# A change to a kernel

A Trainium2 kernel in raw Bass. Each change is traced through the code before it is run; then its result is given, and at the end why.

## The inputs

From the reference program:

~~~python
kernel_name = 'mk_perceiver_d2_seqx_r4_f1c90a'
~~~

The reference program's inputs, by name, type and shape:

~~~text
x: float32 [8, 64, 512]
ctx_1024: float32 [8, 1601, 256]
mask_BxS2_bf1: bool [8, 1601]
L0_xattn_Wq: float32 [512, 512]
L0_xattn_bq: float32 [512]
L0_xattn_Wk: float32 [256, 512]
L0_xattn_bk: float32 [512]
L0_xattn_Wv: float32 [256, 512]
L0_xattn_bv: float32 [512]
L0_xattn_Wkv_dca: float32 [256, 1024]
L0_xattn_bkv_dca: float32 [1024]
L0_xattn_qn_w: float32 [32]
L0_xattn_qn_b: float32 [32]
L0_xattn_kn_w: float32 [32]
L0_xattn_kn_b: float32 [32]
L0_xattn_kn_dca_w: float32 [32]
L0_xattn_kn_dca_b: float32 [32]
L0_xattn_Wo: float32 [512, 512]
L0_xattn_bo: float32 [512]
L0_attn_W_Q: float32 [16, 128, 512]
L0_attn_W_K: float32 [16, 128, 512]
L0_attn_W_V: float32 [16, 128, 512]
L0_attn_W_O: float32 [16, 512, 128]
L0_ffn_gate_w: float32 [8, 512]
L0_ffn_w_up: float32 [1408, 512]
L0_ffn_w_gate: float32 [1408, 512]
L0_ffn_w_down: float32 [512, 1408]
L0_ffn_up_A: float32 [8, 16, 512]
L0_ffn_up_B: float32 [8, 1408, 16]
L0_ffn_gate_A: float32 [8, 16, 512]
L0_ffn_gate_B: float32 [8, 1408, 16]
L0_ffn_down_A: float32 [8, 16, 1408]
L0_ffn_down_B: float32 [8, 512, 16]
L1_xattn_Wq: float32 [512, 2048]
L1_xattn_Wk: float32 [256, 1024]
L1_xattn_Wv: float32 [256, 1024]
L1_xattn_Wo: float32 [2048, 512]
L1_attn_w_qkv: float32 [2560, 512]
L1_attn_w_o: float32 [512, 2048]
L1_ffn_w_up: float32 [1024, 512]
L1_ffn_w_down: float32 [512, 1024]
~~~

## The kernel

This version passes the check below. Parts that the changes do not touch are left out, as marked.

~~~python
from contextlib import ExitStack
import numpy as np
import concourse.bass as bass
import concourse.mybir as mybir
F32 = mybir.dt.float32
F32R = mybir.dt.float32r
BF16 = mybir.dt.bfloat16
U8 = mybir.dt.uint8
U32 = mybir.dt.uint32
ALU = mybir.AluOpType
ACT = mybir.ActivationFunctionType
AX = mybir.AxisListType
P = 128
B, S, D = 8, 64, 512
# ... lines 15 to 17 left out
CC = DKV // P
# ... lines 19 to 24 left out
class Stage:
    held = []
    def __init__(self, nc, name):
        self.nc, self.name, self.stack = nc, name, ExitStack()
# ... lines 29 to 32 left out
    def sb(self, name, shape, dt=F32):
        return self.stack.enter_context(self.nc.sbuf_tensor(f"{self.name}_{name}", shape, dt))
    def psum(self):
        return self.stack.enter_context(self.nc.psum_tensor(f"{self.name}_ps", [P, 8, BANK], F32))
    def sem(self, name):
        Stage.held.append(self.nc.alloc_semaphore(f"{self.name}_{name}"))
        return Stage.held[-1]
class Bank:
    def __init__(self, st, ps, index, uses):
        self.at, self.uses = ps[:, index, :], uses
        self.full, self.free = st.sem(f"full{index}"), st.sem(f"free{index}")
# ... lines 44 to 46 left out
    def wait_full(self, eng, step, use):
        eng.wait_ge(self.full, self.uses * step + use + 1)
        return self.at
    def wait_copied(self, eng, step, use):
        eng.wait_ge(self.free, self.uses * step + use + 2)
class Schedule:
    def __init__(self, steps):
        self.steps, self.part, self.place, self.counts = steps, None, {}, {}
    def begin(self, part):
        self.part = part
    def add(self, name, bank):
# ... lines 58 to 74 left out
class Link:
    def __init__(self, st, name):
        self.sem, self.n = st.sem(name), 0
    def __call__(self, eng, ins):
        ins.then_inc(self.sem, 1)
        self.n += 1
        eng.wait_ge(self.sem, self.n)
# ... lines 82 to 85 left out
class NormTranspose:
    def __init__(self, st, c, ps, banks=(0, 1), transposed=True, apart=False):
        self.c, self.ps, self.banks, self.transposed, self.apart = c, ps, banks, transposed, apart
        self.stats = st.sb("ln_stats", [P, T, 6])
        self.meanvar = st.sb("ln_meanvar", [P, T, 2])
        self.rstd = st.sb("ln_rstd", [P, T])
        self.stats_done = st.sem("ln_stats_done")
        self.meanvar_done = st.sem("ln_meanvar_done")
        self.rstd_done = st.sem("ln_rstd_done")
        self.xn_done = st.sem("ln_xn_done")
        self.flipped = st.sem("ln_flipped")
        self.xT_done = st.sem("ln_xT_done")
# ... lines 98 to 143 left out
class NormSplit(NormTranspose):
    def __init__(self, st, c, ps, banks, xT, apart=False):
        super().__init__(st, c, ps, banks, apart=apart)
        self.xT, self.x_hi, self.x_done = xT, st.sem("ln_x_hi"), st.sem("ln_x_done")
    def turned(self, t):
        src = self.ps[:, self.banks[t], :]
# ... lines 150 to 190 left out
def load_x(nc, c, x):
    with Stage(nc, "load") as st:
        loaded = st.sem("loaded")
# ... lines 194 to 212 left out
class SmallSoftmax:
    def __init__(self, st, scale, mask, groups=T, keys=P):
        self.scale, self.mask, self.groups, self.keys = scale, mask, groups, keys
        self.logits = [st.sb(f"logits{i}", [P, groups, keys]) for i in range(2)]
        self.probs = [st.sb(f"probs{i}", [P, groups, keys]) for i in range(2)]
        self.rowmax = st.sb("rowmax", [P, 2, groups])
        self.rowsum = st.sb("rowsum", [P, 2, groups])
        self.scores_ready = st.sem("scores_ready")
        self.masked = st.sem("masked")
        self.max_done = st.sem("max_done")
        self.shifted = st.sem("shifted")
        self.exp_done = st.sem("exp_done")
        self.sum_done = st.sem("sum_done")
        self.inverse_done = st.sem("inverse_done")
        self.probs_ready = st.sem("probs_ready")
        self.probs_flipped = st.sem("probs_flipped")
# ... lines 229 to 279 left out
        ps = st.psum()
# ... lines 281 to 298 left out
def x0_queries_and_side_keys(nc, c, d, ps, qT, wkv, bk, kn, ctxT, load_context):
    with Stage(nc, "x0a") as st:
        ln = NormTranspose(st, c, ps)
        exact = st.sb("exact", [P, CC, 2, 2, 8 * HD0])
        wq = st.sb("wq", [P, DC, D])
# ... lines 304 to 328 left out
        vec = Link(st, "vec")
# ... lines 330 to 349 left out
        with nc.Block() as block:
            @block.sync
            def _(sp):
                def load(sem, dst, src):
                    sp.dma_start(dst, src).then_inc(sem, 16)
# ... lines 355 to 398 left out
            def _(v):
# ... lines 400 to 431 left out
                weights = [(s, k) for s in range(2) for k in range(CC + 1)]
# ... lines 433 to 585 left out
def x0_main_attention(nc, c, d, ps, qT, wkv, bk, kn, ctxT, y, load_context, y_loaded, load_output, wo, bo, wo_loaded):
    with Stage(nc, "x0b") as st:
# ... lines 588 to 610 left out
        ones = st.sb("ones", [P, 32])
# ... lines 612 to 667 left out
        shifted, exp_done, summed, pv_done = st.sem("shifted"), st.sem("exp_done"), st.sem("summed"), st.sem("pv_done")
# ... lines 669 to 681 left out
        def steps(before, step):
            for e in BEFORE:
                before(e)
            for seq in range(B):
                part = "first" if seq == 0 else "last" if seq == B - 1 else "body"
                for n in range(LAST if part == "last" else TILES):
                    step(part, seq, n)
# ... lines 689 to 1137 left out
HA, HDA = 16, 128
def self_attention_0(nc, c, d):
    with Stage(nc, "a0") as st:
        ps = st.psum()
        wn = [[st.sb(f"wn{u}{k}", [P, D]) for k in range(3)] for u in range(2)]
# ... lines 1143 to 1167 left out
        def window(h, text):
            return [(h + {"W": 1, "N": -1, "F": -1, "V": -1, "O": -2}.get(w[0], 0), w[0], int(w[1:] or 0))
                    for w in text.split()]
        EVEN = "W0 P0 N W1 W2 P1 O F S V G"
        ODD = "W0 P0 N W1 P1 P2 P3 W2 O F S V G"
        STEPS = HA // 2 - 2
# ... lines 1174 to 1181 left out
        for part in ("prologue", "body", "last"):
# ... lines 1183 to 1194 left out
        def wait_full(eng, part, i, name):
            bank, n = sched.find(part, i, name)
            eng.wait_ge(full[bank], n + 1)
            return ps[:, bank, :], free[bank]
        def wait_copied(eng, part, i, name):
            bank, n = sched.find(part, i, name)
            eng.wait_ge(free[bank], n + 2)
        def steps(eng, body):
            body("prologue", 0, 0)
            with eng.Fori(0, STEPS) as i:
                body("body", i, 2 * i + 2)
            body("last", STEPS, HA - 2)
# ... lines 1207 to 1391 left out
HT = HF // P
ALPHA = 2.0
class FirstWeights:
    def __init__(self, st, d):
        self.d = d
        self.wn = [[st.sb(f"wn{u}{k}", [P, D]) for k in range(2)] for u in range(2)]
        self.bn = [[st.sb(f"bn{u}{k}", [P, P]) for k in range(2)] for u in range(2)]
        self.adn = [st.sb(f"adn{u}", [P, P]) for u in range(2)]
        self.wdn = [st.sb(f"wdn{u}", [P, DC, P]) for u in range(2)]
        self.xT = [st.sb(f"xT{i}", [P, DC, B * S], F32R) for i in ("hi", "lo")]
        self.loaded = [st.sem(f"loaded{u}") for u in range(2)]
        self.loaded_d = [st.sem(f"loaded_d{u}") for u in range(2)]
        self.x_hi, self.x_done = st.sem("x_hi"), st.sem("x_done")
    def load(self, sp, u, m):
        d, rows = self.d, bass.ds(m * P, P)
        for k, w in enumerate((d["L0_ffn_w_up"], d["L0_ffn_w_gate"])):
            sp.dma_start(self.wn[u][k][:, :], w[rows, :]).then_inc(self.loaded[u], 16)
        sp.dma_start(self.adn[u][:, :], d["L0_ffn_down_A"][:, :, rows].rearrange("e r h -> (e r) h")
                     ).then_inc(self.loaded[u], 16)
        for k, w in enumerate((d["L0_ffn_up_B"], d["L0_ffn_gate_B"])):
            sp.dma_start(self.bn[u][k][:, :].rearrange("p (e r) -> p e r", e=E),
                         w[:, rows, :].rearrange("e p r -> p e r")).then_inc(self.loaded[u], 16)
# ... lines 1414 to 1418 left out
        ps = st.psum()
# ... lines 1420 to 1427 left out
def ffn_routing(nc, c, d, ps, cb, mk, a0, ad, bdT, first):
    with Stage(nc, "fr") as st:
# ... lines 1430 to 1445 left out
        loaded, loaded_b = st.sem("loaded"), st.sem("loaded_b")
        vec = Link(st, "vec")
# ... lines 1448 to 1454 left out
        with nc.Block() as block:
            @block.sync
            def _(sp):
                for dst, src in ((gw[:, :], d["L0_ffn_gate_w"]), (pick[:, :, :], c.tables["pick"]), (expert[:, :], c.tables["expert"]),
                                 (an[0][:, :], d["L0_ffn_up_A"].rearrange("e r d -> (e r) d")),
                                 (an[1][:, :], d["L0_ffn_gate_A"].rearrange("e r d -> (e r) d"))):
                    sp.dma_start(dst, src).then_inc(loaded, 16)
# ... lines 1462 to 1472 left out
            def _(pe):
                pe.wait_ge(loaded, 80)
# ... lines 1475 to 1533 left out
            def _(v):
# ... lines 1535 to 1553 left out
                v.tensor_tensor(gates, gates, spread(gmax[:, :], S), ALU.subtract).then_inc(exp_in, 1)
# ... lines 1555 to 1557 left out
                v.tensor_tensor(gates, gates, spread(gsum[:, :], S), ALU.mult).then_inc(gates_ready, 1)
                v.wait_ge(loaded, 80)
# ... lines 1560 to 1573 left out
def ffn_hidden(nc, c, d, ps, cb, mk, a0, ad, bdT, first_weights):
    with Stage(nc, "fh") as st:
        split_pair = lambda name, shape: [st.sb(f"{name}{i}", shape, F32R) for i in ("hi", "lo")]
        wn, bn, adn, wdn = first_weights.wn, first_weights.bn, first_weights.adn, first_weights.wdn
        xT, x_hi, x_done = first_weights.xT, first_weights.x_hi, first_weights.x_done
        loaded, loaded_d = first_weights.loaded, first_weights.loaded_d
# ... lines 1580 to 1588 left out
        low = [st.sb(f"low{s}", [P, B * S]) for s in range(2)]
# ... lines 1590 to 1603 left out
        U, G, LOW = ps[:, 2, :], ps[:, 3, :], (ps[:, 4, :], ps[:, 5, :])
        def window(off, text):
            return [(off + {"W": 1, "w": 1, "L": 1, "l": 1, "A": -1}.get(w[0], 0), w[0], int(w[1:] or 0))
                    for w in text.split()]
        TILE = "U0 G0 W0 W1 w0 w1 U1 G1 A0 A1 L l D d"
        STEPS = (HT - 3) // 2
# ... lines 1610 to 1617 left out
        for part in ("prologue", "body", "last"):
# ... lines 1619 to 1628 left out
        def wait_full(eng, part, i, name):
            bank, n = sched.find(part, i, name)
            eng.wait_ge(full[bank], n + 1)
            return ps[:, bank, :], free[bank]
        def wait_copied(eng, part, i, name):
            bank, n = sched.find(part, i, name)
            eng.wait_ge(free[bank], n + 2)
        def steps(eng, body):
            body("prologue", 0, -1)
            with eng.Fori(0, STEPS) as i:
                body("body", i, 2 * i + 1)
            body("last", STEPS, HT - 2)
        def nth_of_parity(part, i, off):
            return (i if part != "prologue" else -1) + (off + 1) // 2
        with nc.Block() as block:
# ... lines 1644 to 1657 left out
            def _(pe):
# ... lines 1659 to 1661 left out
                def body(part, i, first):
                    for off, op, k in plan(part):
                        u, h = (off + 1) % 2, first + off
                        nth = nth_of_parity(part, i, off)
                        if op in "WLD":
                            out, done = wait_free(pe, part, i, (off, op, k))
                            if op == "W" and k == 0:
                                pe.wait_ge(loaded[u], 80 * nth + 80)
# ... lines 1670 to 1701 left out
                for t in range(T):
                    bank = ps[:, (2, 3, 6, 7)[t], :]
                    cols = slice(t * P, (t + 1) * P)
# ... lines 1705 to 1709 left out
                    pe.matmul(bank, low[0][:, cols], bdT[:, :], start=False, stop=True).then_inc(projected, 1)
# ... lines 1711 to 1718 left out
                def body(part, i, first):
                    for off, op, k in plan(part):
                        u, h = (off + 1) % 2, first + off
                        if op in "wld":
                            src, done = wait_full(act, part, i, (off, op.upper(), k))
                        if op == "w":
                            act.activation(wT[u][k][0][:, :], src, ACT.Copy).then_inc(w_hi, 1)
                        if op == "l":
                            act.activation(adT[u][:, :], src[:, 2 * P:3 * P], ACT.Copy).then_inc(w_hi, 1)
                            act.activation(bT[u][0][:, :], src[:, 0:2 * P], ACT.Copy).then_inc(w_hi, 1)
                            if part == "prologue" and h == 0:
                                high_inputs()
                        if op == "d":
                            act.activation(wdT[0][:, bass.ds(h, 1), :].rearrange("p a n -> p (a n)"), src, ACT.Copy
                                           ).then_inc(wd_hi, 1)
                        if op == "U":
                            act.wait_ge(u_ready, 2 * h + k + 1)
                            act.wait_ge(prod_done, 2 * h + k + 1)
                            act.activation(silu[k], U, ACT.Silu).then_inc(silu_done, 1)
                steps(act, body)
            @block.gpsimd
            def _(g_):
                def body(part, i, first):
                    for off, op, k in plan(part):
                        u, h = (off + 1) % 2, first + off
                        if op == "G" and k == 1:
                            hi, lo = (a[:, bass.ds(h, 1), :].rearrange("p a n -> p (a n)") for a in mixed)
                            g_.wait_ge(both_done, h + 1)
                            g_.sem_inc(apart, 1)
                            g_.tensor_copy(hi, both[u][:, :]).then_inc(mixed_hi, 1)
                            g_.wait_ge(mixed_hi, h + 1)
                            g_.sem_inc(apart, 1)
                            split(g_, hi, lo, both[u][:, :]).then_inc(mixed_done, 1)
                steps(g_, body)
            @block.vector
            def _(v):
# ... lines 1755 to 1762 left out
                def body(part, i, first):
                    for off, op, k in plan(part):
# ... lines 1765 to 1781 left out
                        if op == "G":
                            v.wait_ge(silu_done, 2 * h + k + 3)
                            v.wait_ge(g_ready, 2 * h + k + 1)
                            v.tensor_tensor(prod[k], silu[k], G, ALU.mult).then_inc(prod_done, 1)
                            v.wait_ge(prod_done, 2 * h + k + 3)
                            v.tensor_tensor(ch[u][k], prod[k], cb[k][:, :], ALU.mult).then_inc(ch_done, 1)
# ... lines 1788 to 1800 left out
                v.tensor_tensor(low[0][:, :], low[0][:, :], low[1][:, :], ALU.add).then_inc(low_done, 1)
# ... lines 1802 to 1809 left out
OUT_PAIR = 2
# ... lines 1811 to 1813 left out
        ps = st.psum()
# ... lines 1815 to 1829 left out
def x1_queries(nc, c, d, ps, qz, wkT, mask8, load_context, mask_loaded):
    PARTS = H1 // 2
    with Stage(nc, "x1a") as st:
        wq = st.sb("wq", [P, DC, H1 * HD1])
# ... lines 1834 to 1840 left out
        part = lambda i: slice(i * H1 * HD1 // PARTS, (i + 1) * H1 * HD1 // PARTS)
        flips = [Bank(st, ps, 2 + i, 0) for i in range(2)]
        q_banks = [Bank(st, ps, 4 + i, 0) for i in range(2)]
        with nc.Block() as block:
# ... lines 1845 to 1860 left out
            def _(g):
                ln.gpsimd(g)
                g.wait_ge(w_hi, 1)
                split(g, w2[0][:, :, part(0)], w2[1][:, :, part(0)], wq[:, :, part(0)]).then_inc(first_done, 1)
# ... lines 1865 to 1889 left out
            def _(act):
                for bank in (*flips, *q_banks):
                    act.sem_inc(bank.free, 1)
                def high(i):
                    act.wait_ge(wq_loaded[i], 16)
                    act.activation(w2[0][:, :, part(i)], wq[:, :, part(i)], ACT.Copy).then_inc(w_hi, 1)
# ... lines 1896 to 1908 left out
            def _(v):
                ln.vector(v)
                ln.vector_low(v)
                for i in range(1, PARTS):
                    v.wait_ge(w_hi, i + 1)
                    split(v, w2[0][:, :, part(i)], w2[1][:, :, part(i)], wq[:, :, part(i)]).then_inc(w_done, 1)
def x1_attention(nc, c, d, ps, qz, wkT, y, mask8, load_context, y_loaded, mask_loaded):
    with Stage(nc, "x1b") as st:
# ... lines 1917 to 1925 left out
        py = st.sb("py", [P, CC, COLS])
# ... lines 1927 to 1966 left out
        shifted, exp_done, summed = st.sem("shifted"), st.sem("exp_done"), st.sem("summed")
# ... lines 1968 to 1978 left out
        def steps(eng, step):
            for n in range(TILES):
                step("first", 0, 0, n)
            with eng.Fori(0, (B - 2) // 2) as i:
                for par in range(2):
                    for n in range(TILES):
                        step("body", 2 * i + (1 + par), 1 - par, n)
            for n in range(TILES + 22):
                step("last", B - 1, (B - 1) % 2, n)
        with nc.Block() as block:
# ... lines 1989 to 2006 left out
            def _(pe):
# ... lines 2008 to 2031 left out
                def make_output(i, tiles=range(T)):
# ... lines 2033 to 2039 left out
                    last = i == H1 // OUT_PAIR - 1
# ... lines 2041 to 2049 left out
                def step(part, seq, par, n):
# ... lines 2051 to 2060 left out
                    if f is not None:
                        pe.wait_ge(summed, (KT - 1) * (2 * seq + f + 1))
                        pe.wait_ge(rowmax_done, 2 * B if part == "last" and f == 1 else 2 * seq + f + 2)
# ... lines 2064 to 2130 left out
            def _(g_):
                def step(part, seq, par, n):
                    t = lagged(part, n, LAG_SUB)
                    if t is not None and t % KT:
# ... lines 2135 to 2137 left out
                        if kt == 1:
                            g_.wait_ge(sum_flipped, 2 * seq + t // KT + 1)
                            old = ring[0:m, key_slot(par, t - 1, LIFE), :]
                        else:
                            g_.wait_ge(summed, (KT - 1) * (2 * seq + t // KT) + (kt - 1))
                        g_.wait_ge(exp_done, TILES * seq + (t + 1))
                        g_.sem_inc(apart, 1)
                        g_.tensor_tensor(total[half][0:m, :], old, src, ALU.add).then_inc(summed, 1)
                    kt = n - SPLIT_FROM
                    if 0 <= kt < KT:
                        m = size(kt)
                        hi, lo = (a[0:m, kt, :] for a in yv)
                        g_.wait_ge(yv_hi, KT * seq + (kt + 1))
                        split(g_, hi, lo, y[0:m, kt, :]).then_inc(yv_done, 1)
                    if part == "last" and n == FIRST_AT:
                        g_.wait_ge(w_hi, 1)
                        split(g_, *w2[0], wo[0]).then_inc(w_first, 1)
                steps(g_, step)
            @block.vector
            def _(v):
                v.wait_ge(mask_loaded, 2 * B * 16)
                v.tensor_scalar(mask_rows[0:KT * B, :], mask8[:, :], 1.0, BIG, ALU.subtract, ALU.mult).then_inc(mask_ready, 1)
# ... lines 2160 to 2167 left out
                def step(part, seq, par, n):
# ... lines 2169 to 2179 left out
                    if t is not None:
# ... lines 2181 to 2185 left out
                        v.tensor_tensor(slot, slot, ps[0:m, M_BANK, :], ALU.subtract).then_inc(shifted, 1)
                    f = half_at(part, n, 28)
                    if f is not None:
                        inv = inverse[:, f % 2, :]
                        v.wait_ge(sum_flipped, 2 * seq + f + 3)
                        v.tensor_reduce(inv, four(ps[:, X_BANK, :]), AX.X, ALU.add).then_inc(rowsum_done, 1)
# ... lines 2192 to 2199 left out
                    if n < TILES and n % KT:
# ... lines 2201 to 2211 left out
                        v.scalar_tensor_tensor(run[half][0:m, :], ps[0:m, S_BANK + n % 2, :], keymask[0:m, kt:kt + 1],
                                               old, ALU.add, ALU.max).then_inc(max_done, 1)
                    f = half_at(part, n, 13)
                    if f is not None:
                        v.wait_ge(max_flipped, 2 * seq + f + 1)
                        v.tensor_reduce(rowmax[:, f % 2, :], four(ps[:, X_BANK, :]), AX.X, ALU.max).then_inc(rowmax_done, 1)
                    f = half_at(part, n, 30)
                    if f is not None:
                        v.wait_ge(sum_spread, 2 * seq + f + 1)
                        v.wait_ge(out_full, 2 * seq + f + 1)
                        for ch in range(CC):
                            v.wait_ge(out_kept, 2 * (2 * seq + f) + (ch + 1))
                            v.tensor_tensor(py[:, ch, :], out_sb[:, ch, :], ps[:, X_BANK, :], ALU.mult).then_inc(normed, 1)
# ... lines 2225 to 2238 left out
            def _(act):
# ... lines 2240 to 2255 left out
                def step(part, seq, par, n):
# ... lines 2257 to 2281 left out
                    if n < TILES:
# ... lines 2283 to 2287 left out
                        if old is not None:
                            act.wait_ge(p_done, TILES * seq + (old + 1))
                            act.wait_ge(summed, (KT - 1) * (2 * seq + old // KT) + max(old % KT, 1))
# ... lines 2291 to 2315 left out
                    if part == "last" and n == W_AT:
                        high_weights(0)
                    if part == "last" and n == Z_AT:
                        act.wait_ge(out_done, 2 * B + 1)
                        high_rows(0)
                    if part == "last" and n == NEXT_AT:
                        high_rows(1)
                        high_weights(1)
                steps(act, step)
                act.wait_ge(out_done, 2 * B + 2)
                for i in range(2, H1 // OUT_PAIR):
                    act.wait_ge(used, i - 1)
                    high_rows(i)
# ... lines 2329 to 2335 stand in the diff
        wn = [st.sb(f"wn{u}", [P, D]) for u in range(2)]
        won = [st.sb(f"won{u}", [P, DC, P]) for u in range(2)]
# ... lines 2338 to 2372 left out
        def window(off, text):
            return [(off + {"W": 1, "Q": 1, "A": 1, "F": -1, "V": -1, "O": -2}.get(w[0], 0), w[0], int(w[1:] or 0))
                    for w in text.split()]
        HEAD = "W R0 F0 F1 O G S Q N V C"
        INNER = "W R0 F0 F1 O G S Q N V"
        TAIL = "W R0 A0 F0 F1 O G A1 S"
        PAIRS = KVR * PAIRSR
        STEPS = KVR - 1
        def plan(part):
            if part == "prologue":
                return (window(1, "A0 L A1 W X") + window(2, "B") + window(1, "Q") + window(2, "R1 W R0 G S C Q N")
                        + window(3, "W R0 F0 F1 G S Q N V"))
# ... lines 2385 to 2391 stand in the diff
            sched.begin(part)
            fill = 0
            for entry in plan(part):
                for name in fills(*entry):
                    sched.add(name, fill % 4)
                    fill += 1
                if part == "body" and entry in ((2, "B", 0), (1, "Q", 0), (3, "Q", 0)):
# ... lines 2399 to 2403 left out
        def wait_full(eng, part, i, name):
            bank, n = sched.find(part, i, name)
            eng.wait_ge(full[bank], n + 1)
            return ps[:, bank, :], free[bank]
        def wait_copied(eng, part, i, name):
            bank, n = sched.find(part, i, name)
            eng.wait_ge(free[bank], n + 2)
        def head_no(part, i, off):
# ... lines 2412 to 2421 stand in the diff
            def _(sp):
                w = d["L1_attn_w_qkv"]
                def load_query(u, m):
                    sp.dma_start(wn[u][:, :], w[bass.ds(m * P, P), :]).then_inc(wn_loaded[u], 16)
# ... lines 2426 to 2443 left out
                for b in range(2):
                    sp.dma_start(causal[S * b:S * b + S, :], c.tables["causal"][S * b:S * b + S, S * b:S * b + S]
# ... lines 2446 to 2449 left out
                with sp.Fori(0, KVR - 1) as g:
                    sp.wait_ge(kv_done, 2 * g + 2)
                    sp.sem_inc(apart, 1)
                    load_kv(g + 1)
                    for j in range(PAIRSR):
# ... lines 2455 to 2461 stand in the diff
                g_.wait_ge(tables_loaded, 80)
                def body(part, i, first):
                    for off, op, k in plan(part):
                        if op != "R":
                            continue
                        n = rotation_no(part, i, off, k)
                        src = plain[2 if k else off % 2]
                        g_.wait_ge(plain_done, n + 1)
                        first_query = k == 0 and (off + 2) % PAIRSR == 0
# ... lines 2471 to 2478 stand in the diff
                pe.sem_inc(sm.masked, 2)
                def body(part, i, first):
                    for off, op, k in plan(part):
                        u, m, g = off % 2, first + off, head_no(part, i, off)
                        nth = (PAIRSR // 2 * i if part != "prologue" else -2) + (1 + off // 2)
# ... lines 2484 to 2489 left out
                        if op == "W":
                            pe.wait_ge(wn_loaded[u], 16 * nth + 16)
                            pe.sem_inc(apart, 1)
# ... lines 2493 to 2498 stand in the diff
                            for j in range(DC):
# ... lines 2500 to 2555 left out
                        if op == "V":
                            used = [sched.find(part, i, name)[0] for name in fills(off, op, k)]
                            for half in range(2):
                                if sched.find(part, i, (off, "F", half))[0] not in used:
                                    wait_copied(pe, part, i, (off, "F", half))
# ... lines 2561 to 2571 left out
                        if op == "O":
                            pe.wait_ge(z_done, m + 1)
                            pe.wait_ge(wo_done, m + 1)
                            final = part == "last" and off == 1
# ... lines 2576 to 2584 left out
                                      skip_group_check=True)
                steps(pe, body)
# ... lines 2587 to 2599 stand in the diff
                                sm.scalar_exp(act, half, 2 * m + half)
                            continue
                        if op == "V":
# ... lines 2603 to 2610 left out
                        if op == "G":
# ... lines 2612 to 2626 left out
                            act.sem_inc(v_done, 1)
                        if op == "F":
# ... lines 2629 to 2644 stand in the diff
                        if op == "V":
                            for r in range(2):
# ... lines 2647 to 2653 left out
                        if op in "WG":
                            src, done = wait_full(v, part, i, (off, op, k))
                            hi_done, lo_done, (hi, lo) = {"W": (wT_hi, wT_done, wT[u]), "G": (wo_hi, wo_done, woT[u])}[op]
# ... lines 2657 to 2669 left out
                        if op == "R":
# ... lines 2671 to 2673 left out
                            v.tensor_tensor(crossed[:, :], src, sine[:, :], ALU.mult).then_inc(done, 1)
# ... lines 2675 to 2682 left out
                        if op == "N":
                            for half in range(2):
                                sm.vector_after_exp(v, half, 2 * m + half)
                steps(v, body)
                for t in range(T):
                    v.wait_ge(projected, t + 1)
                    v.tensor_tensor(c.X[:, t, :], c.X[:, t, :], ps[:, 4 + t, :], ALU.add)
HI = 1024
# ... lines 2691 to 2736 stand in the diff
        xqT = [st.sb(f"xqT{i}", [P, 8, P], BF16) for i in range(2)]
        h = [st.sb(f"h{i}", [P, HI]) for i in range(2)]
        hT = [st.sb(f"hT{i}", [P, 8, P], F32R) for i in ("hi", "lo")]
# ... lines 2740 to 2746 stand in the diff
        rescale = st.sem("rescale")
        xq_ready, xq_flipped, xqT_done = st.sem("xq_ready"), st.sem("xq_flipped"), st.sem("xqT_done")
        product_ready, up_read, down_read = st.sem("product_ready"), st.sem("up_read"), st.sem("down_read")
        h_ready, h_flipped, h_hi, h_done = st.sem("h_ready"), st.sem("h_flipped"), st.sem("h_hi"), st.sem("h_done")
        W, Y = ps[:, 2:4, :], ps[:, 6:8, :]
# ... lines 2752 to 2756 left out
        with nc.Block() as block:
            @block.gpsimd
            def _(g):
                ln.gpsimd(g)
                for t in range(T):
                    rows = slice(t * P, (t + 1) * P)
                    g.wait_ge(x_hi, t + 1)
                    split(g, xT[0][:, :, rows], xT[1][:, :, rows], c.xT[:, :, rows]).then_inc(x_done, 1)
# ... lines 2765 to 2773 stand in the diff
                        for j in range(4):
                            col = m * D + j * P if k == 0 else j * HI + m * P
                            mm = pe.transpose(out[:, j * P:(j + 1) * P], wq[k][:, col:col + P], identb[:, :])
                        mm.then_inc(w_full, 1)
# ... lines 2778 to 2803 left out
                def multiply(n):
# ... lines 2805 to 2817 left out
                    for o in range(1 if down else 2):
                        for j in range(chunks):
                            rhs = wT[1][:, j, :] if down else wT[0][:, j, o * BANK:(o + 1) * BANK]
                            mm = pe.matmul(Y[:, o, :], xqT[n % 2][:, j, :], rhs, start=(j == 0), stop=(j == chunks - 1))
                        if not down:
# ... lines 2823 to 2836 stand in the diff
                    transform(n)
                    if n == 4:
                        flip_weights(1)
# ... lines 2840 to 2843 left out
            def _(act):
                def copy_weights(k):
                    for m in range(8):
                        n = 8 * k + m
                        act.wait_ge(w_full, n + 1)
                        src = ps[:, 4 + n % 2, :].bitcast(BF16)[:, 0:4 * P].rearrange("p (j n) -> p j n", n=P)
                        dst = wT[0][:, :, m * P:(m + 1) * P] if k == 0 else wT[1][:, m, :].rearrange("p (j n) -> p j n", n=P)
                        act.activation(dst, src, ACT.Copy).then_inc(w_free, 1)
# ... lines 2852 to 2865 left out
                def hidden(n):
# ... lines 2867 to 2870 left out
                    for o in range(2):
                        part = h[t % 2][:, o * BANK:(o + 1) * BANK]
                        act.wait_ge(product_ready, 2 * n + o + 1)
                        if t >= 2:
                            act.wait_ge(h_flipped, 2 * (t - 2) + o + 1)
# ... lines 2876 to 2888 stand in the diff
                    high(n)
                    if n == 4:
                        copy_weights(1)
                    flipped(n - 1)
                    hidden(n - 1)
# ... lines 2894 to 2904 stand in the diff
                    if down:
                        for o in range(2):
# ... lines 2907 to 2915 left out
                    vec(v, v.tensor_reduce(s[:, 0:1], raw, AX.X, ALU.max, apply_absolute_value=True))
# ... lines 2917 to 2919 left out
                    v.tensor_scalar(x, raw, s[:, 1:2], ROUND, ALU.mult, ALU.add).then_inc(walsh_read, 1)
# ... lines 2921 to 2926 left out
                    back = v.tensor_scalar(s[:, 2:3], s[:, 0:1], wscale[:, down:down + 1], 1.0 / LEVELS, ALU.mult, ALU.mult)
                    if down:
                        vec(v, back)
                    else:
                        back.then_inc(rescale, 1)
                def finish(n):
                    t, down = items[n]
                    if down:
# ... lines 2935 to 2952 stand in the diff
LAYERS = [cross_attention_0, self_attention_0, expert_ffn, cross_attention_1, self_attention_1_and_ffn]
def constants():
# ... lines 2955 to 2969 left out
    hadamard = np.ones((1, 1), np.float32)
    while hadamard.shape[0] < P:
        hadamard = np.block([[hadamard, hadamard], [hadamard, -hadamard]])
    return {"cosine": rotary(np.cos), "sine": rotary(np.sin), "turn": turn, "hadamard": hadamard, "causal": causal, "pick": pick, "expert": expert, "identity": np.eye(P, dtype=np.float32), "side_mask": side}
class Chip:
    def __init__(self, sb, tables):
        self.X = sb("X", [P, T, D])
        self.xn = sb("xn", [P, T, D])
        self.xT = sb("xT", [P, DC, B * S])
        self.ident = sb("ident", [P, P])
        self.minus_half = sb("minus_half", [P, 16])
        self.tables = tables
# ... lines 2982 to 3011 left out
~~~

## The check

Each version is built for the chip and then run in the instruction-level simulator with its race detector on. The run must end, and the outputs must be finite and agree with the reference within bounds. A version can fail by a data race, a semaphore race, a deadlock, NaN or inf, wrong values, a read of memory that it has not written, or a refusal by the build. The simulator fills memory that was never written with NaN and refuses most reads of bytes that still belong to an earlier tile. The race detector takes semaphore waits and drains, with what follows from them, as order. Queue order serves between TensorE's matmuls and transposes, except in the row-tile case below; on another engine it does not order a compute instruction's write after an earlier compute instruction's read, whatever the distance. It also counts as data races, when nothing orders them, two engines on one PSUM bank and 32-partition quadrant, reads included; two matmuls from different row tiles of one tiling mode into one bank and quadrant; and two Pool instructions in which different Q7 cores both read or both write the same 16 partitions, the cores being counted from each operand's start partition. A wait on an engine's compute instruction covers its earlier compute instructions. Most reads of SBUF or PSUM bytes last written under another tensor's name are refused, padding included.

## Change 1, to the kernel above

~~~diff
--- before.py
+++ after.py
@@ -2329,7 +2329,7 @@
                     high_weights(i)
 HR, KVR, HDR = 32, 4, 64
 PAIRSR = HR // KVR // 2
-def self_attention_1(nc, c, d, load_after, gpsimd_after, scalar_after):
+def self_attention_1(nc, c, d, ternary):
     with Stage(nc, "a1") as st:
         ps = st.psum()
         split_pair = lambda name, shape: [st.sb(f"{name}{i}", shape, F32R) for i in ("hi", "lo")]
@@ -2385,7 +2385,7 @@
             if part == "body":
                 return (window(0, INNER) + window(1, TAIL) + window(2, "B") + window(1, "Q N") + window(2, "R1")
                         + window(1, "V") + window(2, HEAD) + window(3, INNER))
-            return window(0, INNER) + window(1, "R0 F0 F1 O G S N V") + window(2, "F0 F1 O V") + window(3, "O")
+            return [(0, "Z", 0)] + window(0, INNER) + window(1, "R0 F0 F1 O G S N V") + window(2, "F0 F1 O V") + window(3, "O")
         fills = lambda off, op, k: [] if op in "LXNO" else [(off, op, 0), (off, op, 1)] if op in "SV" else [(off, op, k)]
         sched = Schedule(STEPS)
         for part in ("prologue", "body", "last"):
@@ -2412,10 +2412,13 @@
             return (i if part != "prologue" else -1) + (off + 2) // PAIRSR
         def rotation_no(part, i, off, k):
             return (1 + PAIRSR) * head_no(part, i, off) + (0 if k else 1 + (off + 2) % PAIRSR)
-        def steps(eng, body):
+        def steps(eng, body, between=None):
             body("prologue", 0, -2)
-            with eng.Fori(0, STEPS) as i:
+            if between is not None:
+                between(eng)
+            with eng.Fori(0, STEPS - 1) as i:
                 body("body", i, PAIRSR * i + 2)
+            body("body", STEPS - 1, PAIRSR * (STEPS - 1) + 2)
             body("last", STEPS, PAIRS - 2)
         with nc.Block() as block:
             @block.sync
@@ -2455,7 +2458,6 @@
                         reload(j % 2, PAIRSR * g + (j + 2))
                 for j in range(2):
                     reload(j, PAIRS - 2 + j)
-                load_after(sp)
             @block.gpsimd
             def _(g_):
                 ln.gpsimd(g_)
@@ -2471,8 +2473,8 @@
                         g_.wait_ge(rotated, n if first_query else n + 1)
                         g_.sem_inc(apart, 1)
                         g_.tensor_tensor(straight[k][:, :], src[:, :], cosine[:, :], ALU.mult).then_inc(straight_done, 1)
-                steps(g_, body)
-                gpsimd_after(g_)
+                steps(g_, body, ternary.load)
+                ternary.make_signs(g_)
             @block.tensor
             def _(pe):
                 pe.sem_inc(sm.probs_flipped, 2)
@@ -2493,6 +2495,8 @@
                             for j in range(DC):
                                 mm = pe.transpose(out[:, j * P:(j + 1) * P], wn[u][:, j * P:(j + 1) * P], c.ident[:, :])
                             mm.then_inc(done, 1)
+                        if op == "Z":
+                            ternary.spread_sums(pe, out).then_inc(done, 1)
                         if op == "G":
                             pe.wait_ge(won_loaded[u], 16 * nth + 16)
                             pe.sem_inc(apart, 1)
@@ -2587,13 +2591,17 @@
             @block.scalar
             def _(act):
                 def body(part, i, first):
+                    summed = 0
                     for off, op, k in plan(part):
                         u, m, g = off % 2, first + off, head_no(part, i, off)
+                        if part == "body" and isinstance(i, int) and op in "ON" and summed < 2 * ternary.CHUNKS:
+                            ternary.sum_chunk(act, summed)
+                            summed += 1
                         if op == "L":
                             ln.scalar(act)
                         if op == "X":
                             ln.scalar_exact(act)
-                        if op in "LXNOR":
+                        if op in "LXNORZ":
                             continue
                         if op == "S":
                             for half in range(2):
@@ -2629,16 +2637,26 @@
                             act.sem_inc(sm.probs_flipped, 1)
                             act.activation(pT[k][:, :], src[:, 0:T * S], ACT.Copy).then_inc(done, 1)
                 steps(act, body)
-                scalar_after(act)
             @block.vector
             def _(v):
                 for sem in (*free, rotated):
                     v.sem_inc(sem, 1)
                 v.memset(zeros[:, :].bitcast(F32), 0.0).then_inc(zeroed, 1)
                 ln.vector(v)
+                v.memset(ternary.ones[:, :], 1.0).then_inc(ternary.ones_done, 1)
                 def body(part, i, first):
+                    quantised = 0
                     for off, op, k in plan(part):
                         u, m, g = off % 2, first + off, head_no(part, i, off)
+                        if op == "Z":
+                            src, done = wait_full(v, part, i, (off, op, k))
+                            v.tensor_reduce(ternary.wscale[:, :], src[:, 0:2 * ternary.CHUNKS].rearrange("p (k m) -> p k m", k=2),
+                                            AX.X, ALU.add).then_inc(done, 1)
+                            wait_copied(v, part, i, (off, op, k))
+                            ternary.halves(v)
+                        if part == "last" and (off, op) in ((0, "F"), (0, "O"), (0, "Q"), (1, "F")) and k == 0:
+                            ternary.quantise_chunk(v, quantised)
+                            quantised += 1
                         if op == "L":
                             ln.vector_low(v)
                             v.wait_ge(tables_loaded, 80)
@@ -2691,46 +2709,75 @@
 LEVELS = 127.0
 ROUND = 1.5 * 2.0 ** 23
 FLOOR = 1e-5
+class TernaryWeights:
+    CHUNKS = 4
+    def __init__(self, st, c, d):
+        self.c, self.d = c, d
+        self.wn = [st.sb(f"wn{k}", [P, 4096]) for k in range(2)]
+        self.wq = [st.sb(f"wq{k}", [P, 4096], BF16) for k in range(2)]
+        self.hada = st.sb("hada", [P, P])
+        self.signed = [st.sb(f"signed{i}", [P, 4, P], F32R) for i in range(8)]
+        self.ones = st.sb("ones", [P, P])
+        self.wsum = st.sb("wsum", [P, 2, self.CHUNKS])
+        self.wscale = st.sb("wscale", [P, 2])
+        self.half = st.sb("half", [P, 2, 2])
+        self.low = st.sb("low", [P, 4096], BF16)
+        self.vec = Link(st, "tvec")
+        self.loaded, self.hada_loaded = [st.sem(f"loaded{k}") for k in range(2)], st.sem("hada_loaded")
+        self.signs_done, self.sums_done, self.ones_done = st.sem("signs_done"), st.sem("sums_done"), st.sem("ones_done")
+        self.compared, self.quantised = st.sem("compared"), st.sem("quantised")
+    def load(self, g):
+        d = self.d
+        g.dma_start(self.hada[:, :], self.c.tables["hadamard"]).then_inc(self.hada_loaded, 16)
+        g.dma_start(self.wn[0][:, :].rearrange("p (t n) -> p t n", n=D), d["L1_ffn_w_up"].rearrange("(t p) n -> p t n", p=P)
+                    ).then_inc(self.loaded[0], 16)
+        g.dma_start(self.wn[1][:, :].rearrange("p (t n) -> p t n", n=HI), d["L1_ffn_w_down"].rearrange("(t p) n -> p t n", p=P)
+                    ).then_inc(self.loaded[1], 16)
+    def make_signs(self, g):
+        g.wait_ge(self.hada_loaded, 16)
+        for j in range(4):
+            for m in range(4):
+                sign = -1.0 if bin(m & j).count("1") % 2 else 1.0
+                for neg in range(2):
+                    g.tensor_scalar(self.signed[j + 4 * neg][:, m, :], self.hada[:, :], -sign if neg else sign, None, ALU.mult
+                                    ).then_inc(self.signs_done, 1)
+    def sum_chunk(self, act, n):
+        k, m = divmod(n, self.CHUNKS)
+        cols = slice(1024 * m, 1024 * m + 1024)
+        act.wait_ge(self.loaded[k], 16)
+        if k:
+            act.wait_ge(self.sums_done, n - self.CHUNKS + 1)
+        act.activation(self.low[:, cols], self.wn[k][:, cols], ACT.Abs, accum_out=self.wsum[:, k, m:m + 1]
+                       ).then_inc(self.sums_done, 1)
+    def spread_sums(self, pe, out):
+        pe.wait_ge(self.ones_done, 1)
+        pe.wait_ge(self.sums_done, 2 * self.CHUNKS)
+        return pe.matmul(out[:, 0:2 * self.CHUNKS], self.ones[:, :], self.wsum[:, :, :].rearrange("p k m -> p (k m)"),
+                         start=True, stop=True)
+    def halves(self, v):
+        vec = self.vec
+        vec(v, v.tensor_scalar(self.wscale[:, :], self.wscale[:, :], 1.0 / (HI * D), FLOOR, ALU.mult, ALU.max))
+        v.tensor_scalar(self.half[:, 0, :], self.wscale[:, :], 0.5, None, ALU.mult)
+        vec(v, v.tensor_scalar(self.half[:, 1, :], self.wscale[:, :], -0.5, None, ALU.mult))
+    def quantise_chunk(self, v, m, n=1024):
+        cols = slice(n * m, n * m + n)
+        v.tensor_scalar(self.low[:, cols], self.wn[0][:, cols], self.half[:, 1, 0:1], None, ALU.is_lt
+                        ).then_inc(self.compared, 1)
+        v.wait_ge(self.compared, m + 1)
+        v.scalar_tensor_tensor(self.wq[0][:, cols], self.wn[0][:, cols], self.half[:, 0, 0:1], self.low[:, cols],
+                               ALU.is_gt, ALU.subtract).then_inc(self.quantised, 1)
 def self_attention_1_and_ffn(nc, c, d):
     with Stage(nc, "fw") as st:
-        wn = [st.sb(f"wn{k}", [P, 4096]) for k in range(2)]
-        hada = st.sb("hada", [P, P])
-        signed = [st.sb(f"signed{i}", [P, 4, P], F32R) for i in range(8)]
-        wsum = st.sb("wsum", [P, 2])
-        scrap = st.sb("scrap", [P, 4096], BF16)
-        loaded, hada_loaded = [st.sem(f"loaded{k}") for k in range(2)], st.sem("hada_loaded")
-        signs_done, sums_done = st.sem("signs_done"), st.sem("sums_done")
-        def load(sp):
-            sp.dma_start(hada[:, :], c.tables["hadamard"]).then_inc(hada_loaded, 16)
-            sp.dma_start(wn[0][:, :].rearrange("p (t n) -> p t n", n=D), d["L1_ffn_w_up"].rearrange("(t p) n -> p t n", p=P)
-                         ).then_inc(loaded[0], 16)
-            sp.dma_start(wn[1][:, :].rearrange("p (t n) -> p t n", n=HI), d["L1_ffn_w_down"].rearrange("(t p) n -> p t n", p=P)
-                         ).then_inc(loaded[1], 16)
-        def make_signs(g):
-            g.wait_ge(hada_loaded, 16)
-            for j in range(4):
-                for m in range(4):
-                    sign = -1.0 if bin(m & j).count("1") % 2 else 1.0
-                    for neg in range(2):
-                        g.tensor_scalar(signed[j + 4 * neg][:, m, :], hada[:, :], -sign if neg else sign, None, ALU.mult
-                                        ).then_inc(signs_done, 1)
-        def sum_weights(act):
-            for k in range(2):
-                act.wait_ge(loaded[k], 16)
-                if k:
-                    act.wait_ge(sums_done, k)
-                act.activation(scrap[:, :], wn[k][:, :], ACT.Abs, accum_out=wsum[:, k:k + 1]).then_inc(sums_done, 1)
-        self_attention_1(nc, c, d, load, make_signs, sum_weights)
-        ternary_ffn(nc, c, d, wn, signed, wsum, loaded, signs_done, sums_done, scrap)
-def ternary_ffn(nc, c, d, wn, signed, wsum, loaded, signs_done, sums_done, low):
+        weights = TernaryWeights(st, c, d)
+        self_attention_1(nc, c, d, weights)
+        ternary_ffn(nc, c, d, weights)
+def ternary_ffn(nc, c, d, weights):
     with Stage(nc, "tf") as st:
         ps = st.psum()
-        wq = [st.sb(f"wq{k}", [P, 4096], BF16) for k in range(2)]
+        wn, wq, low, signed, signs_done = weights.wn, weights.wq, weights.low, weights.signed, weights.signs_done
+        wscale, half = weights.wscale, weights.half
         wT = [st.sb("wupT", [P, 4, HI], BF16), st.sb("wdownT", [P, 8, D], BF16)]
         identb = st.sb("identb", [P, P], BF16)
-        ones = st.sb("ones", [P, P])
-        wscale = st.sb("wscale", [P, 2])
-        half = st.sb("half", [P, 2, 2])
         xT = [st.sb(f"xT{i}", [P, DC, B * S], F32R) for i in ("hi", "lo")]
         xh = st.sb("xh", [P, HI])
         xq = [st.sb(f"xq{i}", [P, HI], BF16) for i in range(2)]
@@ -2740,7 +2787,7 @@
         stat = st.sb("stat", [P, T, 2, 4])
         ln = NormTranspose(st, c, ps)
         vec = Link(st, "vec")
-        constants_ready, sums_spread = st.sem("constants_ready"), st.sem("sums_spread")
+        constants_ready = st.sem("constants_ready")
         quantised, w_full, w_free = st.sem("quantised"), st.sem("w_full"), st.sem("w_free")
         x_hi, x_done = st.sem("x_hi"), st.sem("x_done")
         walsh_full, walsh_read = st.sem("walsh_full"), st.sem("walsh_read")
@@ -2765,9 +2812,12 @@
             @block.tensor
             def _(pe):
                 def flip_weights(k):
-                    pe.wait_ge(quantised, k + 1)
+                    if k:
+                        pe.wait_ge(quantised, 1)
                     for m in range(8):
                         n = 8 * k + m
+                        if not k:
+                            pe.wait_ge(weights.quantised, m // 2 + 1)
                         if n >= 2:
                             pe.wait_ge(w_free, n - 1)
                         out = ps[:, 4 + n % 2, :].bitcast(BF16)
@@ -2823,14 +2873,12 @@
                             mm.then_inc(product_ready, 1)
                     if down:
                         mm.then_inc(product_ready, 2)
-                pe.wait_ge(constants_ready, 2)
-                pe.wait_ge(sums_done, 2)
-                pe.matmul(ps[:, 6, 0:2], ones[:, :], wsum[:, :], start=True, stop=True).then_inc(sums_spread, 1)
+                pe.wait_ge(constants_ready, 1)
+                flip_weights(0)
                 ln.tensor(pe)
                 pe.wait_ge(signs_done, 32)
                 transform(0)
                 transform(1)
-                flip_weights(0)
                 pe.wait_ge(w_free, 8)
                 multiply(0)
                 for n in range(2, len(items)):
@@ -2876,13 +2924,13 @@
                         act.activation(part, Y[:, o, :], ACT.Relu, scale=stat[:, t, 0, 2:3]).then_inc(up_read, 1)
                         act.wait_ge(up_read, 2 * t + o + 1)
                         act.activation(part, part, ACT.Square).then_inc(h_ready, 1)
+                copy_weights(0)
                 for t in range(T):
                     act.wait_ge(ln.flipped, t + 1)
                     act.activation(c.xT[:, :, t * P:(t + 1) * P],
                                    ps[:, ln.banks[t % 2], :].rearrange("p (k n) -> p k n", k=DC), ACT.Copy).then_inc(ln.xT_done, 1)
                     act.wait_ge(ln.xT_done, t + 1)
                     act.activation(xT[0][:, :, t * P:(t + 1) * P], c.xT[:, :, t * P:(t + 1) * P], ACT.Copy).then_inc(x_hi, 1)
-                copy_weights(0)
                 flipped(0)
                 hidden(0)
                 for n in range(2, len(items)):
@@ -2894,11 +2942,11 @@
                 flipped(len(items) - 1)
             @block.vector
             def _(v):
-                def quantise_weights(k):
-                    vec(v, v.tensor_scalar(low[:, :], wn[k][:, :], half[:, 1, k:k + 1], None, ALU.is_lt))
-                    v.scalar_tensor_tensor(wq[k][:, :], wn[k][:, :], half[:, 0, k:k + 1], low[:, :],
+                def quantise_down():
+                    vec(v, v.tensor_scalar(low[:, :], wn[1][:, :], half[:, 1, 1:2], None, ALU.is_lt))
+                    v.scalar_tensor_tensor(wq[1][:, :], wn[1][:, :], half[:, 0, 1:2], low[:, :],
                                            ALU.is_gt, ALU.subtract).then_inc(quantised, 1)
-                    v.wait_ge(quantised, k + 1)
+                    v.wait_ge(quantised, 1)
                 def transform(n):
                     t, down = items[n]
                     norm = float(1.0 / np.sqrt(np.float32(width(down))))
@@ -2935,18 +2983,12 @@
                         v.wait_ge(product_ready, 2 * n + 2)
                         v.scalar_tensor_tensor(c.X[:, t, :], ps[:, 6, :], stat[:, t, 1, 2:3], c.X[:, t, :], ALU.mult, ALU.add
                                                ).then_inc(down_read, 1)
-                v.memset(ones[:, :], 1.0).then_inc(constants_ready, 1)
                 v.tensor_copy(identb[:, :], c.ident[:, :]).then_inc(constants_ready, 1)
                 ln.vector(v)
-                v.wait_ge(sums_spread, 1)
-                vec(v, v.tensor_scalar(wscale[:, :], ps[:, 6, 0:2], 1.0 / (HI * D), FLOOR, ALU.mult, ALU.max))
-                v.tensor_scalar(half[:, 0, :], wscale[:, :], 0.5, None, ALU.mult)
-                vec(v, v.tensor_scalar(half[:, 1, :], wscale[:, :], -0.5, None, ALU.mult))
-                quantise_weights(0)
                 for n in range(len(items)):
                     transform(n)
                     if n == 1:
-                        quantise_weights(1)
+                        quantise_down()
                     if n >= 1:
                         finish(n - 1)
                 finish(len(items) - 1)
~~~

### Trace

1. The diff, hunk by hunk.
- `self_attention_1` takes one `ternary` object in place of three callbacks.
- The "last" plan gains a leading `(0, "Z", 0)`. `fills` gives it one fill, so the later fills of that part move one bank on (banks 0 to 3).
- `steps` gains `between`, runs `Fori(0, STEPS - 1)`, then one unrolled body with `i = STEPS - 1`.
- sync: `load_after(sp)` is removed. gpsimd: `ternary.load` runs after the prologue and `make_signs` at the end.
- tensor: op Z runs `spread_sums`, a matmul of `ones` and `wsum` into 8 columns.
- scalar: `sum_chunk` runs in the unrolled body at ops O and N. Z joins the skip list and `scalar_after` goes.
- vector: memset of `ones`, op Z with `halves`, and `quantise_chunk` at chosen entries of "last".
- `TernaryWeights` holds `wn`, `wq`, `low`, `signed`, `wsum`, `wscale`, `half` and the semaphores `loaded`, `sums_done`, `ones_done`, `compared`, `quantised`.
- `ternary_ffn`: `flip_weights(0)` waits on `weights.quantised`. It moves before `ln.tensor`, `copy_weights(0)` moves first on scalar, and vector loses `quantise_weights(0)`.

2. Do the loop trips still add up? `KVR = 4` gives `STEPS = 3`. The loop runs i = 0, 1, with first = 2, 6. The unrolled body has i = 2, first = 10. The last part has i = 3, first = 14 = `PAIRS - 2`, since PAIRS = 16. These are the same values as three loop trips, so the pairs covered are unchanged.

3. Are eight sums issued? `isinstance(i, int)` is meant for the unrolled body only. Entries with op in "ON" there: `window(0, INNER)` gives O, N (2), `window(1, TAIL)` gives O (3), and `window(1, "Q N")` gives N (4). Then `window(2, HEAD)` gives O, N (6) and `window(3, INNER)` gives O, N (8). The cap is `2 * CHUNKS` = 8, so `sums_done` reaches 8, which meets the PE wait `wait_ge(self.sums_done, 2 * self.CHUNKS)`.

4. Do the sums have data and order? `loaded[k]` gets 16 from each of two DMAs issued by gpsimd after the prologue, one per semaphore, and each sum waits 16. For k = 1, chunk n writes the `low` columns of n - 4. The wait is `sums_done >= n - 3`, and ACT's own increments supply it. That write-after-write is ordered.

5. Is Z sound? `ones` is written by vector with `ones_done`, which PE waits on. `wsum` is [P, 2, 4], read as 8 fp32 columns. The matmul increments `full`, vector waits in `wait_full`, reduces PSUM to SBUF `wscale` [P, 2], and `wait_copied` (own free, n + 2) precedes `halves`. `halves` reads `wscale` after a Link wait. Its first half write has no wait of its own, but the second goes through the Link, and a wait on an engine's compute instruction covers its earlier compute instructions. How PE obtains `out` for op Z sits in left-out lines 2484 to 2489.

6. May vector overwrite `low` while ACT still writes it? PE waited for all 8 sums before the matmul, and vector waited for the matmul. That chain orders ACT's writes before `quantise_chunk`, which reads `half` after the Link waits. The operands are SBUF only and legal for vector.

7. How many chunks does vector quantise? The condition is `(off, op) in ((0, "F"), (0, "O"), (0, "Q"), (1, "F")) and k == 0` in part "last". The `window` function shifts offsets: W, Q, A by +1, F and V by -1, O by -2.
- `window(0, INNER)`: W is (1, W), R0 is (0, R), F0 and F1 are (-1, F), O is (-2, O), G (0), S (0), Q is (1, Q), N (0), V (-1). No match: F and O fall below 0, and Q has offset 1, not 0.
- `window(1, "R0 F0 F1 O G S N V")`: F0 is (0, F, 0), a match. F1 has k = 1. O is (-1, O). There is no Q.
- `window(2, "F0 F1 O V")`: F0 is (1, F, 0), a match. O is (0, O, 0), a match.
- `window(3, "O")`: (1, O), no match.
The matches number three: chunks 0, 1 and 2. The entry `(0, "Q")` never occurs.

8. Is the reading of Q's offset right? The body's bank rule names `(1, "Q", 0)` and `(3, "Q", 0)`. With +1, `window(0, INNER)` gives (1, Q) and `window(2, HEAD)` gives (3, Q), which agrees. An offset of 0 would need `window(-1, ...)`, absent from the last plan, which the diff prints whole.

9. Does anything need the fourth chunk? `flip_weights(0)` runs m = 0 to 7 with `pe.wait_ge(weights.quantised, m // 2 + 1)`. The values are 1, 1, 2, 2, 3, 3, 4, 4. The only increment of that semaphore is at the end of `quantise_chunk`, once per call. "last" runs once, so the count ends at 3. `ternary_ffn`'s own `quantised` is another semaphore, raised by `quantise_down`. No added line calls `quantise_chunk` elsewhere, and unchanged lines cannot name it since it is new. At m = 6 PE waits for 4 for ever.

10. What then stands still? `copy_weights(0)` on scalar is now first. It waits `w_full` 7, which never comes, so scalar never reaches its `ln.flipped` work. PE never reaches `ln.tensor`. Nothing on vector depends on a path that could raise `weights.quantised`.

11. Remaining places. `flip_weights(0)` uses banks 4 and 5, apart from the norm's default banks 0 and 1, and waits `constants_ready` 1 for `identb`, raised by the single remaining increment. `quantise_down` reuses `low` on vector, but vector issues it after `transform(1)`, which needs PE beyond the stall. `wq` (16 KiB per partition) and `ones` now live beside the attention stage. That stage's buffers are largely left out, so the total cannot be formed.

12. Weighing. A space refusal or an unseen guard for op Z could come earlier, but no printed line shows either. The missing fourth increment is certain on every schedule: three increments against a wait for four. The forecast is that PE will stop at m = 6 of `flip_weights(0)` and the run will not end.

Verdict before the run: it deadlocks (chance of passing: 4 in 100).

### Result

The version deadlocked.

~~~text
DeadlockException: Deadlock detected!
simulate(): machine quiescent with 32 timeline(s) still parked — deadlock:
  core 0 I-26429: parked on SemWait { wait: SyncWait { sync_type: semaphore, id: 166, ant_name: Some("tf_x_hi"), wait_mode: sem_ge_imm, wait_value: Some(1), wait_reg: None }, receive_overhead_ns: 35 }
  core 0 I-26474: parked on SemWait { wait: SyncWait { sync_type: semaphore, id: 108, ant_name: Some("fw_quantised"), wait_mode: sem_ge_imm, wait_value: Some(4), wait_reg: None }, receive_overhead_ns: 12 }
  core 0 I-26929: parked on SemWait { wait: SyncWait { sync_type: semaphore, id: 164, ant_name: Some("tf_w_full"), wait_mode: sem_ge_imm, wait_value: Some(7), wait_reg: None }, receive_overhead_ns: 8 }
[cut]
~~~

## Trying a fix

Steps 7 and 9 found this fault. TensorE is parked at `fw_quantised` 4, ScalarE at `tf_w_full` 7 and GpSimd at `tf_x_hi` 1 behind them. The selector's `(0, "Q")` never occurs; `(1, "Q")` does once, supplying the fourth chunk after Z.

~~~diff
--- before.py
+++ after.py
@@ -2655,5 +2655,5 @@
                             wait_copied(v, part, i, (off, op, k))
                             ternary.halves(v)
-                        if part == "last" and (off, op) in ((0, "F"), (0, "O"), (0, "Q"), (1, "F")) and k == 0:
+                        if part == "last" and (off, op) in ((0, "F"), (0, "O"), (1, "Q"), (1, "F")) and k == 0:
                             ternary.quantise_chunk(v, quantised)
                             quantised += 1
~~~

The last part now matches (1, Q), (0, F), (1, F) and (0, O), once each, so chunks 0 to 3 run in order and the count reaches 4. All follow Z and `halves`, and no buffer is added. The earlier deadlock may have hidden a fault in the reordered `ternary_ffn`, such as bank use around `flip_weights(0)` in left-out lines, or a value moved by the new sum order. Neither shows in the printed code, so a pass is likely. Chance of passing: 88 in 100.

The patched version passed the check.

The run confirms that four chunks are quantised, that `flip_weights(0)` gets past its last wait, and that no fault in `ternary_ffn` or in the new sum order fails the check; the patched version was not run on a chip. The patch cures the fault: the last quarter of `wq[0]` is now computed. It adds no wait and gives up no part of the change. The printed code shows no second place to mend.

## Why change 1 failed

An at-least wait can pass only if the increments issued reach its value, and a selector that names offsets of `window`'s entries must be written in the offsets that `window` yields. Both rules come from the code. Before the change `quantise_weights(0)` ran unconditionally over the whole weight, and TensorE waited for its single increment, so no plan entry could be missed. A chip would hang too (not run); the Trainium skill's page on debugging hangs lists an unsatisfiable semaphore wait as a usual cause.

The trace in hindsight. The forecast was right, by the real cause. Steps 7 and 9 decided it, and both hold when recounted; step 10's stall of scalar is in the message too. Step 5 left `out` for op Z to unprinted lines, and step 11 left the space total and the order around `low` open. The first result settles that the build found room and that the run got past Z to `flip_weights(0)`. The patched version keeps those lines and passes the check, so none of them fails it.

To carry over. When work is hooked onto entries of a software-pipelined plan, expand the plan with its offset shifts, count the entries that match, and compare that count with the highest value any engine waits for.
